# A change to a kernel

A Trainium2 kernel in raw Bass. Each change is traced through the code before it is run; then its result is given, and at the end why.

## The inputs

The reference program's inputs, by name, type and shape:

~~~text
x: float32 [100000, 64]
src: int32 [25000]
dst: int32 [25000]
edge_attr_64: float32 [25000, 64]
L0_gnn_W1: float32 [64, 64]
L0_gnn_b1: float32 [64]
L0_gnn_W2: float32 [64, 64]
L0_gnn_b2: float32 [64]
L1_gnn_W1: float32 [64, 64]
L1_gnn_b1: float32 [64]
L1_gnn_gamma1: float32 [64]
L1_gnn_beta1: float32 [64]
L1_gnn_W2: float32 [64, 64]
L1_gnn_b2: float32 [64]
L1_gnn_gamma2: float32 [64]
L1_gnn_beta2: float32 [64]
L1_gnn_W3: float32 [64, 64]
L1_gnn_b3: float32 [64]
L1_gnn_gamma3: float32 [64]
L1_gnn_beta3: float32 [64]
~~~

## The kernel

This version passes the check below. Parts that the changes do not touch are left out, as marked.

~~~python
import concourse.bass as bass
from concourse import mybir
from contextlib import ExitStack
F32 = mybir.dt.float32
F16 = mybir.dt.float16
I32 = mybir.dt.int32
ACT = mybir.ActivationFunctionType
ALU = mybir.AluOpType
AX = mybir.AxisListType
P = 128
N, E, F = 100000, 25000, 64
HYPER = 3125
# ... lines 13 to 15 left out
NC = -(-N // CHUNK)
NP = NC * CHUNK
SLOTS = 4
KEPT = 36
KEPT_G = 28
LOAD_LEAD = 3
GW = F + 1
SPILLED = (-(-(NC - KEPT) // 2), (NC - KEPT) // 2)
TAIL_P = (N - (NC - 1) * CHUNK) // G
COLS = NC * G
DUMMY = NP
TILES = -(-E // P)
LANES = 7
STEPS = TILES // LANES
ROUNDS = STEPS // SLOTS
DEPTH = 2
WINDOWS = STEPS // DEPTH
TURN_CHUNKS = NC // ROUNDS
REACH = DEPTH - 1
EP = TILES * P
# ... lines 36 to 42 stand in the diff
def node_chunks(table, rows=NP):
    return table[0:rows, :].rearrange("(c p g) f -> c p (g f)", p=P, g=G)
def window_of(i, b):
    return i * (SLOTS // DEPTH) + b // DEPTH
def chunk_of(view, c):
    return view[bass.ds(c, 1), :, :].rearrange("a p n -> (a p) n")
class Net:
    def __init__(self, nc, ctx, early_ctx, args):
        self.nc, self.args = nc, args
        def sb(name, shape, dt=F32):
            return ctx.enter_context(nc.sbuf_tensor(name, shape, dt))
        def early(name, shape, dt=F32):
            return early_ctx.enter_context(nc.sbuf_tensor(name, shape, dt))
# ... lines 56 to 66 left out
        self.hyper1 = dram("hyper1_rows", (HROWS, HW))
        self.hyper2 = dram("hyper2_rows", (HROWS, HW))
        self.src_padded = dram("src_padded", (TILES, P), I32)
        self.dst_padded = dram("dst_padded", (TILES, P), I32)
        self.same_dst = dram("same_dst", (TILES, P, P))
        self.summed = dram("summed_rows", (STEPS, P, LANES * F))
        self.src_idx = sb("src_idx", [P, TILES], I32)
        self.dst_idx = sb("dst_idx", [P, TILES], I32)
        self.bounds = sb("bounds", [1, 2], I32)
# ... lines 76 to 79 left out
        self.part = sb("part", [P, 1])
# ... lines 81 to 87 left out
        self.before = early("before", [P, P])
        self.src_f = early("src_f", [P, TILES])
        self.dst_f = early("dst_f", [P, TILES])
        self.light = early("light", [P, TILES])
        self.clip_idx = early("clip_idx", [P, TILES], I32)
        self.light_idx = early("light_idx", [P, TILES], I32)
# ... lines 94 to 97 left out
def wait_alone(engine, sem, value, net):
    engine.wait_ge(sem, value)
    engine.sem_inc(net.passed, 1)
class Chain:
    def __init__(self, engine, sem, base=0):
        self.engine, self.sem, self.base, self.n = engine, sem, base, 0
    def __call__(self, instruction):
        self.n += 1
        instruction.then_inc(self.sem, 1)
        self.engine.wait_ge(self.sem, self.base + self.n)
def load_tables(net):
    nc, a = net.nc, net.args
    with ExitStack() as ctx:
        def sb(name, shape, dt=F32):
            return ctx.enter_context(nc.sbuf_tensor(f"load_{name}", shape, dt))
        def sem(name):
            return ctx.enter_context(nc.semaphore(f"load_{name}"))
# ... lines 115 to 120 left out
        step_no = sb("step_no", [P, TILES])
        light_no = sb("light_no", [P, TILES])
        flags = sb("flags", [1, 2])
        far_equal = sb("far_equal", [P, TILES - REACH])
# ... lines 125 to 138 left out
        with nc.Block() as block:
            @block.sync
            def _(sp):
# ... lines 142 to 154 left out
                for name, table in (("src", net.src_padded), ("dst", net.dst_padded)):
                    sp.dma_start(table[0:P, :], rows[name][:, 0, :]).then_inc(padded_out, 16)
                    sp.dma_start(table[P:TILES, :], rows[name][0:ROWS2, 1, :]).then_inc(padded_out, 16)
                sp.wait_ge(padded_out, 64)
            @block.scalar
            def _(act):
                act.wait_ge(zero_ready, 4)
                small = [(net.conv_w[0][:, :], a["L0_gnn_W1"]), (net.conv_w[1][:, :], a["L0_gnn_W2"])]
                for i, name in enumerate(("L0_gnn_b1", "L0_gnn_b2")):
                    small.append((net.conv_b[i][:, :], a[name].rearrange("(o f) -> o f", o=1).broadcast_to([P, F])))
                for i in range(3):
                    for h in range(2):
                        part = slice(h * F, (h + 1) * F)
                        small.append((net.gcn_w[i][part, part], a[f"L1_gnn_W{i + 1}"]))
                        for table, name in ((net.gcn_b, "b"), (net.gamma, "gamma"), (net.beta, "beta")):
                            small.append((table[part, i:i + 1], a[f"L1_gnn_{name}{i + 1}"].rearrange("(f o) -> f o", o=1)))
                for dst, src in small:
                    act.dma_start(dst, src).then_inc(weights_in, 16)
                act.dma_start(net.hyper1.rearrange("(p r) f -> p (r f)", p=P), zero[:, 0:HROWS // P * HW]).then_inc(net.prepared, 16)
                act.dma_start(net.hyper2.rearrange("(p r) f -> p (r f)", p=P), zero[:, 0:HROWS // P * HW]).then_inc(net.prepared, 16)
# ... lines 175 to 179 left out
            def _(pool):
# ... lines 181 to 189 left out
                nc.gpsimd.affine_select(out=net.ident[:, :], in_=net.ident[:, :], compare_op=ALU.not_equal, fill=1.0,
                                        base=0, pattern=[[-1, P]], channel_multiplier=1).then_inc(consts_ready, 1)
                step(nc.gpsimd.memset(net.before[:, :], 1.0))
                nc.gpsimd.affine_select(out=net.before[:, :], in_=net.before[:, :], compare_op=ALU.is_gt, fill=0.0,
                                        base=0, pattern=[[-1, P]], channel_multiplier=1).then_inc(consts_ready, 1)
                step(nc.gpsimd.memset(net.pair_mean[:, :], 0.0))
                for off in (-F, 0, F):
                    step(nc.gpsimd.affine_select(out=net.pair_mean[:, :], in_=net.pair_mean[:, :],
                                                 compare_op=ALU.not_equal, fill=0.5, base=off,
                                                 pattern=[[-1, P]], channel_multiplier=1))
                nc.gpsimd.iota(net.part[:, :], pattern=[[0, 1]], base=0, channel_multiplier=1,
                               allow_small_or_imprecise_dtypes=True).then_inc(consts_ready, 1)
                nc.gpsimd.iota(step_no[:, :], pattern=[[1, STEPS], [0, LANES]], base=1, channel_multiplier=0,
                               allow_small_or_imprecise_dtypes=True).then_inc(consts_ready, 1)
                nc.gpsimd.iota(chunk_end[:, :], pattern=[[CHUNK, NC]], base=CHUNK, channel_multiplier=0,
                               allow_small_or_imprecise_dtypes=True).then_inc(consts_ready, 1)
                nc.gpsimd.iota(window_no[:, :, :], pattern=[[0, NC], [1, WINDOWS]], base=1, channel_multiplier=0,
                               allow_small_or_imprecise_dtypes=True).then_inc(consts_ready, 1)
            @block.vector
            def _(dve):
# ... lines 210 to 219 left out
                for name, table in (("src", net.src_f), ("dst", net.dst_f)):
                    step(nc.vector.tensor_copy(table[:, :], cols[name][:, 0:TILES]))
                step(nc.vector.tensor_copy(net.src_idx[:, :], net.src_f[:, :]))
                step(nc.vector.tensor_scalar(net.light[:, :], net.dst_f[:, :], float(HYPER), None, ALU.is_lt))
                step(nc.vector.tensor_scalar(net.clip_idx[:, :], net.dst_f[:, :], float(HYPER - 1), None, ALU.min))
                step(nc.vector.tensor_tensor(far_equal[:, :], net.dst_f[:, 0:TILES - REACH], net.dst_f[:, REACH:TILES], ALU.is_equal))
                step(nc.vector.tensor_reduce(far_any[:, :], far_equal[:, :], AX.X, ALU.max))
                step(nc.vector.tensor_tensor(last_tile[:, 1:2], last_tile[:, 1:2], far_any[:, :], ALU.max))
                step(nc.vector.tensor_reduce(lowest[:, :], net.dst_f[:, :].rearrange("p (m t) -> p m t", m=WINDOWS), AX.X, ALU.min))
# ... lines 229 to 234 left out
                step(nc.vector.tensor_copy(net.bounds[:, :], flags[:, :]))
# ... lines 236 to 242 left out
            def _(pe):
                pe.wait_ge(consts_ready, 8)
                pe.wait_ge(rows_ready, 3)
                for name in ("src", "dst"):
                    nc.tensor.transpose(cols[name][:, 0:P], rows_f[name][:, 0, :], net.ident[:, :]).then_inc(cols_ready, 1)
                    nc.tensor.transpose(cols[name][:, P:TILES], rows_f[name][0:ROWS2, 1, :],
# ... lines 249 to 259 left out
def count_nodes(net):
    nc = net.nc
    half = COLS // 2
    with ExitStack() as ctx:
        def sb(name, shape, dt=F32):
            return ctx.enter_context(nc.sbuf_tensor(f"count_{name}", shape, dt))
        def sem(name):
            return ctx.enter_context(nc.semaphore(f"count_{name}"))
        iota_col = sb("iota_col", [P, COLS], F16)
        iota_part = sb("iota_part", [P, P], F16)
        ints = [sb(f"ints{i}", [P, TILES], I32) for i in range(3)]
        col_f = {n: sb(f"{n}_col", [P, TILES]) for n in ("src", "dst")}
        part_f = {n: sb(f"{n}_part", [P, TILES]) for n in ("src", "dst")}
        hot_col = {n: [sb(f"{n}_hot_col{u}", [P, COLS], F16) for u in range(LANES)] for n in ("src", "dst")}
        minus_part = [sb(f"minus_{n}_part", [P, TILES]) for n in ("dst", "src")]
        distance = [sb(f"distance{k}", [P, 2, LANES, P], F16) for k in range(2)]
        hot_part = [sb(f"hot_part{k}", [P, 2, LANES, P], F16) for k in range(2)]
        light_part = sb("light_part", [P, P], F16)
        one = sb("one", [P, 1])
        nothing = sb("nothing", [P, 512], F16)
        dst_row = [sb(f"dst_row{i}", [P, LANES, P], I32) for i in range(2)]
        same = [sb(f"same{i}", [P, LANES, P]) for i in range(2)]
        earlier = [sb(f"earlier{i}", [P, LANES, P]) for i in range(2)]
# ... lines 283 to 289 stand in the diff
        names = ("dst", "src", "light")
        counts = {n: [ctx.enter_context(nc.psum_tensor(f"{n}_count{h}", [P, 512], F32)) for h in range(2)] for n in names}
        iotas_ready, hots_ready, hots_used = sem("iotas_ready"), sem("hots_ready"), sem("hots_used")
        light_hot, light_used, counted = sem("light_hot"), sem("light_used"), sem("counted")
        part_step = sem("part_step")
        rows_in = [sem("rows_in0"), sem("rows_in1")]
        rows_used = sem("rows_used")
        same_out = [sem("same_out0"), sem("same_out1")]
        dve_step, earlier_ready, earlier_used, degree_ready, root_ready = sem("dve_step"), sem("earlier_ready"), sem("earlier_used"), sem("degree_ready"), sem("root_ready")
        scalars_ready, scalars_out = sem("scalars_ready"), sem("scalars_out")
        dst_rows = net.dst_padded.rearrange("(i u) k -> i u k", u=LANES)
        same_dst = net.same_dst.rearrange("(i u) p k -> i p u k", u=LANES)
        with nc.Block() as block:
            @block.gpsimd
            def _(pool):
                nc.gpsimd.iota(iota_col[:, :], pattern=[[1, COLS]], base=0, channel_multiplier=0,
                               allow_small_or_imprecise_dtypes=True).then_inc(iotas_ready, 1)
                nc.gpsimd.iota(iota_part[:, :], pattern=[[1, P]], base=0, channel_multiplier=0,
# ... lines 308 to 313 stand in the diff
                    for k in range(2):
                        pool.wait_ge(rows_used, 2 * i + (k + 1))
                        pool.wait_ge(earlier_used, 2 * i)
                        nc.gpsimd.tensor_tensor(earlier[k][:, :, :], same[k][:, :, :],
                                                net.before[:, :].rearrange("p (o k) -> p o k", o=1).broadcast_to([P, LANES, P]),
                                                ALU.mult).then_inc(earlier_ready, 1)
            @block.sync
            def _(sp):
                def load_rows(i):
                    for k in range(2):
                        sp.wait_ge(rows_used, 2 * i + k - 1)
                        sp.dma_start(dst_row[k][:, :, :],
                                     dst_rows[bass.ds(2 * i + k, 1), :, :].broadcast_to([P, LANES, P])).then_inc(rows_in[k], 16)
# ... lines 327 to 332 left out
                with sp.Fori(X_PIECES + 1, STEPS // 2) as i:
# ... lines 334 to 337 left out
            def _(act):
                def part_hots(i, k):
                    act.wait_ge(part_step, 4 * i)
                    for n in range(2):
                        for u in range(LANES):
                            last = nc.scalar.activation(distance[k][:, n, u, :], iota_part[:, :], ACT.Abs,
                                                        bias=minus_part[n][:, bass.ds(2 * LANES * i + (LANES * k + u), 1)])
                    last.then_inc(part_step, 1)
                    act.wait_ge(part_step, 4 * i + (2 * k + 1))
                    if k or not isinstance(i, int):
                        act.wait_ge(hots_used, 2 * LANES * i + LANES * (k - 1))
                    nc.scalar.activation(hot_part[k][:, :, :, :], distance[k][:, :, :, :], ACT.Relu, scale=-1.0, bias=one[:, :]
                                         ).then_inc(part_step, 1)
                def store_same(i, k):
# ... lines 352 to 358 stand in the diff
                with act.Fori(1, STEPS // 2) as i:
                    for k in range(2):
                        part_hots(i, k)
                        store_same(i, k)
                for k in range(2):
                    act.wait_ge(same_out[k], 16 * (STEPS // 2))
                act.wait_ge(degree_ready, 1)
                nc.scalar.activation(net.dinv[:, :], net.dinv[:, :], ACT.Sqrt).then_inc(root_ready, 1)
                act.wait_ge(scalars_ready, 1)
                act.dma_start(net.node_scalars.rearrange("(c p g) o -> p c (g o)", p=P, g=G),
                              pairs[:, :, :].rearrange("p (c g) o -> p c (g o)", g=G)).then_inc(scalars_out, 16)
                act.wait_ge(scalars_out, 16)
            @block.vector
            def _(dve):
                step = Chain(dve, dve_step)
                for name, table in (("src", net.src_f), ("dst", net.dst_f)):
                    step(nc.vector.tensor_copy(ints[0][:, :], table[:, :]))
                    step(nc.vector.tensor_scalar(ints[1][:, :], ints[0][:, :], 11, 4, ALU.logical_shift_right, ALU.logical_shift_left))
                    step(nc.vector.tensor_scalar(ints[2][:, :], ints[0][:, :], G - 1, None, ALU.bitwise_and))
                    step(nc.vector.tensor_tensor(col_f[name][:, :], ints[1][:, :], ints[2][:, :], ALU.add))
                    step(nc.vector.tensor_scalar(ints[1][:, :], ints[0][:, :], 4, P - 1, ALU.logical_shift_right, ALU.bitwise_and))
# ... lines 380 to 386 stand in the diff
                                                col_f[name][:, bass.ds(t, 1)], None, ALU.is_equal).then_inc(hots_ready, 1)
                def compare(i, k, sent):
                    dve.wait_ge(rows_in[k], 16 * i + 16)
                    dve.wait_ge(same_out[k], sent)
                    col = dst_cols[:, bass.ds(2 * i + k, 1), :].rearrange("p a u -> p (a u)")
                    nc.vector.tensor_tensor(same[k][:, :, :], dst_row[k][:, :, :],
                                            col.rearrange("p (u o) -> p u o", o=1).broadcast_to([P, LANES, P]),
                                            ALU.is_equal).then_inc(rows_used, 1)
                def sum_earlier(s, k):
                    dve.wait_ge(earlier_ready, s + 1)
                    nc.vector.tensor_reduce(earlier_cols[:, bass.ds(s, 1), :].rearrange("p a u -> p (a u)"),
                                            earlier[k][:, :, :], AX.X, ALU.add).then_inc(earlier_used, 1)
                dst_cols = net.dst_f[:, :].rearrange("p (i u) -> p i u", u=LANES)
# ... lines 400 to 403 left out
                with dve.Fori(0, STEPS // 2 - 1) as i:
# ... lines 405 to 410 left out
                compare(STEPS // 2 - 1, 1, 16 * (STEPS // 2 - 1))
                for u in range(LANES):
                    dve.wait_ge(hots_used, TILES - 2 * LANES + u + 1)
                    one_hots(TILES - LANES + u, u)
                for k in range(2):
                    sum_earlier(STEPS - 2 + k, k)
                dve.wait_ge(earlier_used, STEPS)
                dve.wait_ge(hots_used, TILES)
                n_light = dve.value_load(net.bounds[0:1, 0:1], min_val=1, max_val=STEPS)
                with dve.Fori(0, n_light * LANES) as i:
                    dve.wait_ge(light_used, i)
                    nc.vector.tensor_scalar(hot_col["src"][0][:, :], iota_col[:, :],
                                            col_f["src"][:, bass.ds(i, 1)], None, ALU.is_equal).then_inc(light_hot, 1)
                    nc.vector.tensor_scalar(light_part[:, :], iota_part[:, :],
                                            part_f["src"][:, bass.ds(i, 1)], net.light[:, bass.ds(i, 1)],
                                            ALU.is_equal, ALU.mult).then_inc(light_hot, 1)
                step(nc.vector.tensor_scalar(first[:, :], n_earlier[:, :], 0.0, None, ALU.is_equal))
# ... lines 428 to 438 stand in the diff
                    part = slice(h * half, (h + 1) * half)
                    step(nc.vector.tensor_scalar(net.dinv[:, part], counts["dst"][h][:, 0:half], 1.0, None, ALU.add))
                    step(nc.vector.tensor_copy(members[:, part], counts["src"][h][:, 0:half]))
                    step(nc.vector.tensor_tensor(far[:, part], members[:, part], counts["light"][h][:, 0:half], ALU.subtract))
                dve.engine_nop().then_inc(degree_ready, 1)
                step(nc.vector.tensor_scalar(members[:, :], members[:, :], 1.0, None, ALU.max))
                step(nc.vector.reciprocal(inverse, members[:, :]))
                nc.vector.tensor_tensor(net.far_share[:, :], far, inverse, ALU.mult).then_inc(scalars_ready, 1)
                dve.wait_ge(root_ready, 1)
# ... lines 448 to 454 stand in the diff
                with pe.Fori(0, STEPS // 2) as i:
                    for k in range(2):
                        pe.wait_ge(part_step, 4 * i + (2 * k + 2))
                        for u in range(LANES):
                            pe.wait_ge(hots_ready, 4 * LANES * i + 2 * (LANES * k + u + 1))
                            for n, name in enumerate(("dst", "src")):
                                for h in range(2):
                                    last = nc.tensor.matmul(counts[name][h][:, 0:half], hot_part[k][:, n, u, :],
                                                            hot_col[name][u][:, h * half:(h + 1) * half], start=False, stop=False)
                            last.then_inc(hots_used, 1)
                n_light = pe.value_load(net.bounds[0:1, 0:1], min_val=1, max_val=STEPS)
                with pe.Fori(0, n_light * LANES) as i:
# ... lines 467 to 475 left out
def nodes_to_hyperedges(net, stage, sems):
# ... lines 477 to 479 left out
    with ExitStack() as ctx:
        def sb(name, shape, dt=F32):
            return ctx.enter_context(nc.sbuf_tensor(f"h{stage}_{name}", shape, dt))
# ... lines 483 to 486 left out
        same = sb("same", [P, LANES, P])
        sums = ctx.enter_context(nc.psum_tensor(f"h{stage}_sums", [P, 512], F32))
        idx_ready, gathered, same_in, act_in, act_out, msg_ready, sums_ready, summed_ready, added = (sems[n][0] for n in
# ... lines 490 to 492 left out
        def light_rounds(engine):
            n = engine.value_load(net.bounds[0:1, 0:1], min_val=1, max_val=STEPS)
# ... lines 495 to 501 left out
        with nc.Block() as block:
            @block.sync
            def _(sp):
                if stage == 0:
                    zero_conv(sp, net, CONV_PIECES // 2, CONV_PIECES)
                tiles = net.same_dst.rearrange("(i u) p k -> i p u k", u=LANES)
                loop, first = light_rounds(sp)
                with loop as i:
                    r = i + first
                    sp.wait_ge(sums_ready, r)
                    sp.dma_start(same[:, :, :], tiles[bass.ds(i, 1), :, :, :].rearrange("a p u k -> (a p) u k")).then_inc(same_in, 16)
                if stage == 0:
                    sp.wait_ge(net.prepared, 16 * (4 + X_PIECES + CONV_PIECES))
# ... lines 515 to 520 stand in the diff
                    for u in range(LANES):
                        at = bass.IndirectOffsetOnAxis(ap=src_i[:, u:u + 1], axis=0)
                        pool.indirect_dma_start(out=got[:, u, :], out_offset=None, in_=source[:, :], in_offset=at).then_inc(gathered, 16)
                        if stage == 1:
# ... lines 525 to 534 stand in the diff
                with loop as i:
                    r = i + first
                    step = Chain(dve, dve_step, i * n_steps)
                    wait_alone(dve, added, 16 * LANES * r, net)
                    nc.vector.tensor_copy(src_i[:, :], tiles_of(net.src_idx, i)).then_inc(idx_ready, 1)
                    nc.vector.tensor_copy(to_i[:, :], tiles_of(net.light_idx, i)).then_inc(idx_ready, 1)
                    light = tiles_of(net.light, i)
                    dve.wait_ge(gathered, 16 * LANES * r + 16 * LANES)
                    if stage == 0:
                        step(nc.vector.tensor_reduce(mean[:, :], got[:, :, :], AX.X, ALU.add))
                        step(nc.vector.tensor_scalar(mean[:, :], mean[:, :], 1.0 / F, None, ALU.mult))
                        step(nc.vector.tensor_tensor(got[:, :, :], got[:, :, :], over_features(mean[:, :]), ALU.subtract))
                        step(nc.vector.tensor_tensor(work[:, :, :], got[:, :, :], got[:, :, :], ALU.mult))
                        nc.vector.tensor_reduce(scale[:, :], work[:, :, :], AX.X, ALU.add).then_inc(act_in, 1)
# ... lines 549 to 552 left out
                    else:
                        dve.wait_ge(scal_in, 16 * LANES * i + 16 * LANES)
                        step(nc.vector.tensor_tensor(work[:, :, :], over_tiles(net.e1_last[:, :]), scal[:, :, 0:1].broadcast_to([P, LANES, F]), ALU.mult))
                        step(nc.vector.tensor_tensor(got[:, :, :], got[:, :, :], work[:, :, :], ALU.add))
                        step(nc.vector.tensor_tensor(got[:, :, :], got[:, :, :], scal[:, :, 1:2].broadcast_to([P, LANES, F]), ALU.mult))
                        step(nc.vector.tensor_tensor(got[:, :, :], got[:, :, :], over_tiles(net.conv_b[0][:, :]), ALU.add))
# ... lines 559 to 584 left out
def hyperedges_to_nodes(net, stage, sems):
# ... lines 586 to 589 left out
    with ExitStack() as ctx:
        def sb(name, shape, dt=F32):
            return ctx.enter_context(nc.sbuf_tensor(f"n{stage}_{name}", shape, dt))
# ... lines 593 to 596 left out
        same, earlier = sb("same", [P, LANES, P]), sb("earlier", [P, LANES, P])
        n_earlier, row, dummy = sb("n_earlier", [P, LANES]), sb("row", [P, LANES]), sb("dummy", [P, 1])
        turned = ctx.enter_context(nc.psum_tensor(f"n{stage}_turned", [P, 1024], F32))
        product = ctx.enter_context(nc.psum_tensor(f"n{stage}_product", [P, 512], F32))
        last_in, idx_ready, to_ready, gathered, row_in, row_used = (sems[n][0] for n in
            ("n_last_in", "n_idx_ready", "n_to_ready", "n_gathered", "n_row_in", "n_row_used"))
        mean_ready, turned_ready, mean_t_ready, product_ready, summed_ready, added, scal_in = (sems[n][0] for n in
# ... lines 604 to 607 left out
        def light_rounds(engine):
            n = engine.value_load(net.bounds[0:1, 0:1], min_val=1, max_val=STEPS)
# ... lines 610 to 614 left out
        with nc.Block() as block:
# ... lines 616 to 626 left out
            def _(pool):
                loop, first = light_rounds(pool)
                with loop as i:
# ... lines 630 to 639 left out
                    for u in range(LANES):
                        pool.indirect_dma_start(out=target[:, :], out_offset=bass.IndirectOffsetOnAxis(ap=to_i[:, u:u + 1], axis=0),
                                                in_=summed[:, u * F:(u + 1) * F], in_offset=None, compute_op=ALU.add).then_inc(added, 16)
                        wait_alone(pool, added, 16 * LANES * r + 16 * (u + 1), net)
            @block.vector
            def _(dve):
                step = Chain(dve, dve_step)
                step(nc.vector.tensor_scalar(dummy[:, :], net.part[:, :], float(DUMMY), None, ALU.add))
# ... lines 648 to 655 left out
                step(nc.vector.tensor_copy(last_row[:, :], product[:, 0:F]))
                assert step.n == before_loop
                with loop as i:
                    r = i + first
                    step = Chain(dve, dve_step, i * n_steps + before_loop)
                    wait_alone(dve, added, 16 * LANES * r, net)
# ... lines 662 to 669 left out
                    step(nc.vector.tensor_reduce(n_earlier[:, :], earlier[:, :, :], AX.X, ALU.add))
                    step(nc.vector.tensor_scalar(n_earlier[:, :], n_earlier[:, :], 0.0, None, ALU.is_equal))
                    step(nc.vector.tensor_scalar(row[:, :], src, dummy[:, :], None, ALU.subtract))
                    step(nc.vector.tensor_tensor(row[:, :], row[:, :], n_earlier[:, :], ALU.mult))
                    nc.vector.tensor_scalar(to_i[:, :], row[:, :], dummy[:, :], None, ALU.add).then_inc(to_ready, 1)
# ... lines 675 to 686 left out
                    nc.vector.tensor_copy(summed[:, :], product[:, 0:LANES * F]).then_inc(summed_ready, 1)
            @block.tensor
            def _(pe):
                def through_w(n, tiles, to_sum):
# ... lines 691 to 695 left out
                    for u in range(tiles):
                        last = nc.tensor.matmul(product[:, u * F:(u + 1) * F], mean_t[:, u * P:(u + 1) * P],
# ... lines 698 to 704 left out
def chunk_ticks(engine, *stages, peeled=1, spills=True, kept=KEPT):
    last_lag = max(lag for _, lag in stages)
    turn = kept // SLOTS if spills else NC // SLOTS
    def ticks(i, at, k_range=range(SLOTS)):
        for k in k_range:
            for step, lag in stages:
                n = SLOTS * at + k - lag
                if 0 <= n < NC:
                    step(SLOTS * i + (k - lag), n % SLOTS, i + (n // SLOTS - at), n < kept)
    for i in range(peeled):
        ticks(i, i)
    with engine.Fori(peeled, turn) as i:
        ticks(i, turn - 1)
    if spills:
        for i in range(turn, turn + peeled):
            ticks(i, i)
        with engine.Fori(turn + peeled, NC // SLOTS) as i:
            ticks(i, turn + peeled)
    ticks(NC // SLOTS, NC // SLOTS, range(1 + last_lag))
# ... lines 724 to 728 left out
def norm_nodes(net):
    nc = net.nc
    with ExitStack() as ctx:
        def sb(name, shape, dt=F32):
            return ctx.enter_context(nc.sbuf_tensor(f"ln_{name}", shape, dt))
        def sem(name):
            return ctx.enter_context(nc.semaphore(f"ln_{name}"))
# ... lines 736 to 758 left out
        def ticks(engine, *stages):
            chunk_ticks(engine, *stages, peeled=2, spills=False)
        with nc.Block() as block:
# ... lines 762 to 774 left out
            def _(pool):
                for k in range(2):
                    nc.gpsimd.memset(far_share[k][:, :], 1.0).then_inc(ones_ready, 1)
                def deviation(c, k, i, kept):
                    pool.wait_ge(mean_ready, c + 1)
                    wait_chunks(pool, h_ready, 0, c - (SLOTS - 1))
                    nc.gpsimd.tensor_tensor(dev[k][:, :, :], xt[k][:, :, :], over_features(mean[k][:, :]), ALU.subtract).then_inc(dev_ready, 1)
# ... lines 782 to 786 left out
            def _(dve):
# ... lines 788 to 791 left out
                step(nc.vector.tensor_tensor(to_rows[:, :, :], to_rows[:, :, :], over_nodes(b2_row[:, :]), ALU.add))
                assert step.n == constants
                def add(c, k, i, kept):
# ... lines 795 to 797 left out
                    nc.vector.tensor_tensor(flat(xt[k]), flat(xt[k]), far_ps[k % 2][:, :], ALU.add).then_inc(x_ready, 1)
                    dve.wait_ge(x_ready, c + 1)
                    step(nc.vector.tensor_reduce(mean[k][:, :], xt[k][:, :, :], AX.X, ALU.add))
                    nc.vector.tensor_scalar(mean[k][:, :], mean[k][:, :], 1.0 / F, None, ALU.mult).then_inc(mean_ready, 1)
                def variance(c, k, i, kept):
                    dve.wait_ge(sq_ready, c + 1)
                    nc.vector.tensor_reduce(var[k][:, :], sq[k % 2][:, :, :], AX.X, ALU.add).then_inc(var_ready, 1)
# ... lines 805 to 809 left out
                ticks(dve, (scales, 5), (variance, 4), (add, 2))
            @block.tensor
            def _(pe):
                def turn(c, k, i, kept):
# ... lines 814 to 816 left out
                def far_rows(c, k, i, kept):
                    pe.wait_ge(shares_ready, c + 1)
                    wait_chunks(pe, x_ready, 0, c - 1)
                    for half in range(2):
                        part = slice(half * 512, (half + 1) * 512)
                        last = nc.tensor.matmul(far_ps[k % 2][:, part], shares[k % 2][:, :],
                                                flat(to_rows)[:, part], start=True, stop=True)
                    last.then_inc(far_ready, 1)
                pe.wait_ge(dve_step, constants)
                ticks(pe, (turn, 0), (far_rows, 1))
# ... lines 827 to 852 left out
def gather_edges(net, layer, sems):
    nc = net.nc
    with ExitStack() as ctx:
        def sb(name, shape, dt=F32):
            return ctx.enter_context(nc.sbuf_tensor(f"e{layer}_{name}", shape, dt))
        src_i = [sb(f"src_i{b}", [P, LANES], I32) for b in range(SLOTS)]
        same = [sb(f"same{b}", [P, LANES, P]) for b in range(SLOTS)]
# ... lines 860 to 865 left out
        steps, rounds = layer * STEPS, layer * ROUNDS
        src_cols = net.src_idx[:, :].rearrange("p (m u q) -> p m u q", u=LANES, q=DEPTH)
        same_dst = net.same_dst.rearrange("(m u q) p k -> m q p u k", u=LANES, q=DEPTH)
        with nc.Block() as block:
            @block.sync
            def _(sp):
                v_parts, y_parts = (t.rearrange("(s a b) f -> s a (b f)", s=STEPS, a=64) for t in (net.v[0:NP, :], net.y))
# ... lines 873 to 883 left out
                sp.wait_ge(v_copied, 16 * STEPS * (layer + 1))
# ... lines 885 to 941 left out
def normalise_and_gather(net, layer, sems, affine, g_kept):
    nc = net.nc
    with ExitStack() as ctx:
        def sb(name, shape, dt=F32):
            return ctx.enter_context(nc.sbuf_tensor(f"g{layer}_{name}", shape, dt))
        src_i = [sb(f"src_i{b}", [P, LANES], I32) for b in range(SLOTS)]
        same = [sb(f"same{b}", [P, LANES, P]) for b in range(SLOTS)]
# ... lines 949 to 958 left out
        steps, rounds = layer * STEPS, layer * ROUNDS
# ... lines 960 to 983 left out
        with nc.Block() as block:
# ... lines 985 to 1015 left out
            def _(dve):
# ... lines 1017 to 1019 left out
                def work(i, kept):
                    step = Chain(dve, norm_step, (i + past * ROUNDS) * steps_of_round)
                    def edge_step(b):
# ... lines 1023 to 1028 left out
                        nc.vector.tensor_tensor(summed[b][:, :, :], summed[b][:, :, :], edge_offset[:, :, :], ALU.add).then_inc(summed_ready, 1)
                        if not (isinstance(i, int) and i == ROUNDS - 1):
                            take_src(i + 1, b)
                    def chunk(j):
# ... lines 1033 to 1041 left out
                        nc.vector.tensor_tensor(v_out[q][:, :, :], v_out[q][:, :, :], node_offset[q][:, :, :], ALU.add).then_inc(v_ready, 1)
# ... lines 1043 to 1048 left out
            def _(act):
# ... lines 1050 to 1056 left out
                def work(i, kept):
# ... lines 1058 to 1061 left out
                    def chunk(j):
                        if j < TURN_CHUNKS - 1:
                            offsets(i, j + 1)
                        elif not (isinstance(i, int) and i == ROUNDS - 1):
# ... lines 1066 to 1090 left out
def add_and_transform(net, layer, sems, stats, out_kept):
    nc = net.nc
    final = layer == 2
    n_kept = KEPT if final else KEPT_G
    with ExitStack() as ctx:
        def sb(name, shape, dt=F32):
            return ctx.enter_context(nc.sbuf_tensor(f"t{layer}_{name}", shape, dt))
# ... lines 1098 to 1104 left out
        if not final:
# ... lines 1106 to 1110 left out
        add_in, added, loaded, out_stored = sems["add_in"], sems["added"], sems["loaded"], sems["z_stored"]
# ... lines 1112 to 1114 left out
        steps, rounds = layer * STEPS, layer * ROUNDS
        chunks, halves = layer * NC, 2 * layer * NC
        def z_half(c, k, h, kept):
            if kept and final:
# ... lines 1119 to 1124 left out
        with nc.Block() as block:
            @block.sync
            def _(sp):
# ... lines 1128 to 1131 left out
                with sp.Fori(1, ROUNDS) as i:
                    for b in range(SLOTS):
                        for u in range(LANES):
                            sp.wait_ge(added[u], 16 * SLOTS * i + 16 * (steps + b + 1 - SLOTS))
                        stage(i, b)
            @block.gpsimd
            def _(pool):
                unsorted = pool.value_load(net.bounds[0:1, 1:2], min_val=0, max_val=1)
# ... lines 1140 to 1142 left out
                def add(i, b):
# ... lines 1144 to 1146 left out
                    for u in reversed(range(LANES)):
                        if u < LANES - 1:
                            pool.wait_ge(added[u + 1], (before + 16) * unsorted)
                        else:
                            pool.wait_ge(added[0], before * unsorted)
                        wait_alone(pool, added[u], before, net)
                        pool.indirect_dma_start(out=net.v[:, :], out_offset=bass.IndirectOffsetOnAxis(ap=dst_i[b][:, u:u + 1], axis=0),
                                                in_=to_add[b][:, u, :], in_offset=None, compute_op=ALU.add).then_inc(added[u], 16)
                with pool.Fori(0, ROUNDS) as i:
                    for b in range(SLOTS):
                        take_dst(i, b)
                        add(i, b)
                for u in range(LANES):
                    pool.wait_ge(added[u], 16 * (steps + STEPS))
            @block.vector
            def _(dve):
# ... lines 1163 to 1182 left out
                chunk_ticks(dve, (scale, 0), (count, 3), *([] if final else [(back_rows, 3)]), kept=n_kept)
            @block.tensor
            def _(pe):
                def turn(c, k, i, kept):
# ... lines 1187 to 1190 left out
                        t = nc.tensor.transpose(t_ps[j // 4][:, j % 4 * P:(j % 4 + 1) * P],
                                                rows[k][:, 2 * j:2 * j + 2, :].rearrange("p g f -> p (g f)"), net.ident[:, :])
                        if j % 4 == 3:
                            t.then_inc(t_ready, 1)
                def product(c, k, i, kept):
                    for h in range(2):
                        wait_chunks(pe, z_ready, halves, 2 * c + (h - 1))
                        pe.wait_ge(turned_ready, 2 * c + (halves + h + 1))
                        nc.tensor.matmul(m_ps[h][:, :], net.gcn_w[layer][:, :],
                                         turned[k % 2][:, h * 512:(h + 1) * 512], start=True, stop=True).then_inc(m_ready, 1)
                def back(c, k, i, kept):
                    pe.wait_ge(z_ready, 2 * c + (halves + 2))
                    wait_chunks(pe, g_ready, chunks, c - 1)
# ... lines 1204 to 1210 stand in the diff
                    wait_chunks(act, t_ready, halves, 2 * (c - (SLOTS - 1)))
                    n = act.value_load(net.windows[0:1, bass.ds(c, 1)], min_val=0, max_val=WINDOWS)
                    for u in range(LANES):
                        act.wait_ge(added[u], n * (16 * DEPTH) + 16 * steps)
                    act.dma_start(rows[k][:, :, :].rearrange("p g f -> p (g f)"), chunk_of(v, c)).then_inc(loaded[k], 16)
                def copy(c, k, i, kept):
                    wait_chunks(act, m_ready, halves, 2 * (c - 1))
                    for h in range(2):
                        part = slice(h * 512, (h + 1) * 512)
                        act.wait_ge(t_ready, 2 * c + (halves + h + 1))
                        nc.scalar.activation(turned[k % 2][:, part], t_ps[h][:, :], ACT.Copy).then_inc(turned_ready, 1)
                def relu(c, k, i, kept):
                    if not final:
                        wait_chunks(act, counted, halves, 2 * (c - 1))
                        wait_chunks(act, back_ready, chunks, c - 1)
                    elif not kept:
# ... lines 1227 to 1232 left out
                    if final and not kept:
# ... lines 1234 to 1238 left out
                chunk_ticks(act, (load, 0), (copy, LOAD_LEAD), (relu, LOAD_LEAD + 1), *([] if final else [(store, LOAD_LEAD + 2)]),
                            peeled=2, kept=n_kept)
                for k in range(2):
                    act.wait_ge(out_stored[k], 16 * (stored_before[k] + (SPILLED[k] if final else NC // 2 + (k < NC % 2))))
def batch_norm_factors(net, layer, sems, stats, factor, offset, affine):
    nc = net.nc
    with ExitStack() as ctx:
        def sb(name, shape, dt=F32):
            return ctx.enter_context(nc.sbuf_tensor(f"f{layer}_{name}", shape, dt))
# ... lines 1248 to 1251 left out
        final = layer == 2
        diagonal = sb("diagonal", [F, 2 * F])
        affine_ps = ctx.enter_context(nc.psum_tensor(f"f{layer}_affine_ps", [P, 512], F32))
        with nc.Block() as block:
            @block.vector
            def _(dve):
# ... lines 1258 to 1260 left out
                nc.vector.scalar_tensor_tensor(out=moments[:, 1:2], in0=mv[:, 0:1], scalar=mv[:, 0:1], in1=mv[:, 1:2],
                                               op0=ALU.mult, op1=ALU.add).then_inc(moments_ready, 1)
# ... lines 1263 to 1265 left out
                nc.vector.tensor_tensor(var[:, :], mixed[:, 1:2], square[:, :], ALU.subtract).then_inc(var_ready, 1)
# ... lines 1267 to 1270 left out
                step(nc.vector.tensor_tensor(offset[:, :], net.beta[:, layer:layer + 1], offset[:, :], ALU.subtract))
                assert step.n == 8
                if not final:
                    for n, column in enumerate((factor, offset)):
# ... lines 1275 to 1279 left out
            def _(pe):
                pe.wait_ge(moments_ready, layer + 1)
                nc.tensor.matmul(mixed[:, 0:2], net.pair_mean[:, :], moments[:, :], start=True, stop=True).then_inc(mixed_ready, 1)
                if not final:
# ... lines 1284 to 1289 left out
def normalise(net, layer, sems, factor, offset, out, z_kept):
    nc = net.nc
    with ExitStack() as ctx:
        def sb(name, shape, dt=F32):
            return ctx.enter_context(nc.sbuf_tensor(f"b{layer}_{name}", shape, dt))
# ... lines 1295 to 1304 left out
        with nc.Block() as block:
            @block.sync
            def _(sp):
# ... lines 1308 to 1313 left out
                chunk_ticks(sp, (load, 0))
            @block.scalar
            def _(act):
# ... lines 1317 to 1323 left out
                chunk_ticks(act, (norm, 0))
            @block.tensor
            def _(pe):
                def turn(c, k, i, kept):
# ... lines 1328 to 1332 left out
                chunk_ticks(pe, (turn, 0))
            @block.vector
            def _(dve):
                def finish(c, k, i, kept):
# ... lines 1337 to 1339 left out
                    nc.vector.tensor_tensor(rows[k][:, :, :], got, rows[k][:, :, :], ALU.add).then_inc(rows_ready, 1)
                chunk_ticks(dve, (finish, 0))
            @block.gpsimd
            def _(pool):
# ... lines 1344 to 1353 left out
                chunk_ticks(pool, (store, 0))
                for k in range(SLOTS):
                    pool.wait_ge(stored[k], 16 * (slot_rounds(k) + (k == 0)))
def build_network(nc, args, out, upto=99):
    with ExitStack() as ctx:
        early_ctx = ExitStack()
        net = Net(nc, ctx, early_ctx, args)
        def sems(names, n):
            return {name: [ctx.enter_context(nc.semaphore(f"{name}{k}")) for k in range(n)] for name in names}
# ... lines 1363 to 1379 left out
        node_sems = sems(("add_in",), SLOTS) | sems(("added",), LANES)
# ... lines 1381 to 1411 left out
~~~

## The check

Each version is built for the chip and then run in the instruction-level simulator with its race detector on. The run must end, and the outputs must be finite and agree with the reference within bounds. A version can fail by a data race, a semaphore race, a deadlock, NaN or inf, wrong values, a read of memory that it has not written, or a refusal by the build. The simulator fills memory that was never written with NaN and refuses most reads of bytes that still belong to an earlier tile.

## Change 1, to the kernel above

~~~diff
--- before.py
+++ after.py
@@ -36,7 +36,7 @@
 PAD_NODE = NP - 1
 ROWS2 = TILES - P
 HDUMMY = HYPER
-HROWS = 26 * P
+HROWS = 32 * P
 X_PIECES = 10
 CONV_PIECES = 20
 HW = F + 1
@@ -283,7 +283,7 @@
         n_earlier = sb("n_earlier", [P, TILES])
         first = sb("first", [P, TILES])
         row = sb("row", [P, TILES])
-        dummy = sb("dummy", [P, 1])
+        dummy = sb("dummy", [P, TILES])
         lane_dummy = sb("lane_dummy", [P, TILES])
         members = sb("members", [P, COLS])
         pairs = sb("pairs", [P, COLS, 2])
@@ -308,6 +308,8 @@
                                allow_small_or_imprecise_dtypes=True).then_inc(iotas_ready, 1)
                 nc.gpsimd.memset(nothing[:, :], 0.0).then_inc(iotas_ready, 1)
                 nc.gpsimd.memset(one[:, :], 1.0).then_inc(iotas_ready, 1)
+                nc.gpsimd.iota(dummy[:, :], pattern=[[0, STEPS], [P, LANES]], base=HDUMMY, channel_multiplier=1,
+                               allow_small_or_imprecise_dtypes=True).then_inc(iotas_ready, 1)
                 nc.gpsimd.iota(lane_dummy[:, :], pattern=[[0, WINDOWS], [P, LANES], [0, DEPTH]], base=DUMMY, channel_multiplier=1,
                                allow_small_or_imprecise_dtypes=True).then_inc(iotas_ready, 1)
                 with pool.Fori(0, STEPS // 2) as i:
@@ -352,7 +354,7 @@
                     act.wait_ge(rows_used, 2 * i + (k + 1))
                     act.dma_start(same_dst[bass.ds(2 * i + k, 1), :, :, :].rearrange("a p u k -> (a p) u k"),
                                   same[k][:, :, :]).then_inc(same_out[k], 16)
-                act.wait_ge(iotas_ready, 7)
+                act.wait_ge(iotas_ready, 8)
                 for k in range(2):
                     part_hots(0, k)
                     store_same(0, k)
@@ -380,7 +382,7 @@
                     step(nc.vector.tensor_copy(part_f[name][:, :], ints[1][:, :]))
                 for minus, name in zip(minus_part, ("dst", "src")):
                     nc.vector.tensor_scalar(minus[:, :], part_f[name][:, :], -1.0, None, ALU.mult).then_inc(iotas_ready, 1)
-                dve.wait_ge(iotas_ready, 7)
+                dve.wait_ge(iotas_ready, 8)
                 def one_hots(t, u):
                     for name in ("dst", "src"):
                         nc.vector.tensor_scalar(hot_col[name][u][:, :], iota_col[:, :],
@@ -428,11 +430,10 @@
                 step(nc.vector.tensor_tensor(row[:, :], net.dst_f[:, :], lane_dummy[:, :], ALU.subtract))
                 step(nc.vector.tensor_tensor(row[:, :], row[:, :], first[:, :], ALU.mult))
                 step(nc.vector.tensor_tensor(net.dst_idx[:, :], row[:, :], lane_dummy[:, :], ALU.add))
-                step(nc.vector.tensor_scalar(dummy[:, :], net.part[:, :], float(HDUMMY), None, ALU.add))
-                step(nc.vector.tensor_scalar(row[:, :], net.dst_f[:, :], dummy[:, :], None, ALU.subtract))
+                step(nc.vector.tensor_tensor(row[:, :], net.dst_f[:, :], dummy[:, :], ALU.subtract))
                 step(nc.vector.tensor_tensor(row[:, :], row[:, :], first[:, :], ALU.mult))
                 step(nc.vector.tensor_tensor(row[:, :], row[:, :], net.light[:, :], ALU.mult))
-                step(nc.vector.tensor_scalar(net.light_idx[:, :], row[:, :], dummy[:, :], None, ALU.add))
+                step(nc.vector.tensor_tensor(net.light_idx[:, :], row[:, :], dummy[:, :], ALU.add))
                 dve.wait_ge(counted, 1)
                 far, inverse = pairs[:, :, 0], pairs[:, :, 1]
                 for h in range(2):
@@ -448,7 +449,7 @@
                 step(nc.vector.reciprocal(net.dinv[:, :], net.dinv[:, :]))
             @block.tensor
             def _(pe):
-                pe.wait_ge(iotas_ready, 7)
+                pe.wait_ge(iotas_ready, 8)
                 for n in names:
                     for h in range(2):
                         last = nc.tensor.matmul(counts[n][h][:, :], nothing[:, 0:P], nothing[:, :], start=True, stop=False)
@@ -515,6 +516,7 @@
             @block.gpsimd
             def _(pool):
                 loop, first = light_rounds(pool)
+                one_by_one = pool.value_load(net.bounds[0:1, 1:2], min_val=0, max_val=1)
                 with loop as i:
                     r = i + first
                     wait_alone(pool, idx_ready, 2 * r + 2, net)
@@ -525,10 +527,15 @@
                             pool.indirect_dma_start(out=scal[:, u, :], out_offset=None, in_=net.node_scalars[:, :],
                                                     in_offset=at).then_inc(scal_in, 16)
                     wait_alone(pool, summed_ready, r + 1, net)
-                    for u in range(LANES):
+                    order = [*range(0, LANES, 2), *range(1, LANES, 2)]
+                    for n, u in enumerate(order):
+                        if u == 1:
+                            wait_alone(pool, added, 16 * LANES * r + 16 * n, net)
+                        elif n > 0:
+                            wait_alone(pool, added, 16 * LANES * r + one_by_one * (16 * n), net)
                         pool.indirect_dma_start(out=table[:, :], out_offset=bass.IndirectOffsetOnAxis(ap=to_i[:, u:u + 1], axis=0),
                                                 in_=summed[:, u, :], in_offset=None, compute_op=ALU.add).then_inc(added, 16)
-                        wait_alone(pool, added, 16 * LANES * r + 16 * (u + 1), net)
+                    wait_alone(pool, added, 16 * LANES * (r + 1), net)
             @block.vector
             def _(dve):
                 loop, first = light_rounds(dve)
@@ -1204,7 +1211,7 @@
                     for j in range(G // 2):
                         t = nc.tensor.transpose(b_ps[k % 2][:, j * P:(j + 1) * P], z_out[k % 2][:, j * P:(j + 1) * P], net.ident[:, :])
                     t.then_inc(back_ready, 1)
-                chunk_ticks(pe, (turn, 0), (product, 1), *([] if final else [(back, 2)]), kept=n_kept)
+                chunk_ticks(pe, (turn, 0), *([] if final else [(back, 2)]), (product, 1), kept=n_kept)
             @block.scalar
             def _(act):
                 def load(c, k, i, kept):
~~~

### Trace

1. Hunks in order.
- `HROWS` goes from 26*P to 32*P: the shapes of `hyper1` and `hyper2`, and the slice `zero[:, 0:HROWS // P * HW]`.
- `dummy` in `count_nodes` becomes [P, TILES].
- A pool `iota` fills it and increments `iotas_ready`.
- The act, dve and pe waits on `iotas_ready` go from 7 to 8.
- The DVE computation of `dummy` goes, and two `tensor_scalar` become `tensor_tensor`.
- `nodes_to_hyperedges`: pool loads `bounds[0:1, 1:2]`, the scatter-adds run even lanes then odd lanes, and the waits on `added` change.
- `add_and_transform`: PE stage order becomes turn, back, product.

2. Constants: E = 25000 gives TILES = 196, STEPS = 28, WINDOWS = 14. The 49 chunks behind the 12 turns use G = 16, consistent with the shifts 11 and 4 in `count_nodes`.

3. Is the hyper table large enough? The new dummy rows are 3125 + 128*u + p, at most 3125 + 768 + 127 = 4020, and HROWS is now 4096. With the old 3328 rows lanes 2 to 6 would have run out of bounds. The zeroing covers the new rows through the same constant: 32 * 65 = 2080 columns per partition instead of 1690. The declaration of `zero` is among the left-out lines, so its width cannot be checked here. The view `"(p r) f -> p (r f)"` gives 2080 columns on the DRAM side, which matches the slice.

4. Iota shape: pattern `[[0, STEPS], [P, LANES]]` names 28 * 7 = 196 elements for a [P, 196] output. `step_no` in `load_tables` takes the same two-level form over the same shape. Tile 7s + u gets 3125 + 128u + p. Do the light rounds take tiles in that order? `tiles_of` is left out, but `same_dst` is read there as `"(i u) p k -> i p u k"`, so lane u of round i is tile 7i + u, and the lane offsets agree. The values stay below 2^24, so fp32 holds them exactly.

5. Count of `iotas_ready`: pool gives iota_col, iota_part, nothing, one, dummy, lane_dummy = 6; the two `minus_part` writes give 2; the total is 8. A wait for 8 therefore needs every increment. Act, dve and pe each use 8 in the printed lines. DVE's two minus writes precede its own wait, and pool issues its six before any wait, so no cycle arises.

6. Reads of `dummy`: DVE reads it long after `dve.wait_ge(iotas_ready, 8)`, which orders the pool write ahead. Both operands are SBUF, start at partition 0 and have shape [P, TILES]. The arithmetic is (dst - dummy) * first * light + dummy: either dst exactly or dummy exactly. Each instruction goes through `step`, so the same-engine read after write is covered by a semaphore. Removing one chained step lowers `dve_step` by one; the waits of that Chain count from its own n, and no printed line elsewhere in `count_nodes` waits on it. The growth of 780 bytes per partition is small.

7. The scatter-adds. `order` is [0, 2, 4, 6, 1, 3, 5]. Flag 0, round r:
- lane 0 is issued; lanes 2, 4, 6 wait `added` >= 112r, already met after the previous round;
- lane 1 (n = 4) waits 112r + 64, which only the four full increments together reach;
- lanes 3 and 5 wait 112r again, and the closing wait asks 112(r + 1).

Round 0 has values 0, 64, 112; round 1 has 112, 176, 224. Flag 1: waits 16, 32, 48, 64, 80, 96 and 112 above the base, one DMA at a time.

8. Can different increments meet a wait? The Trainium skill's DMA page warns that two DMAs sharing a semaphore can fill an intermediate count. Here 64 and 112 are the sum of everything issued so far, so no partial mixture reaches them. The repeated 112r waits guard nothing and were met earlier. With flag 1 only one DMA is outstanding at each wait. DVE's `wait_alone(dve, added, 16 * LANES * r, net)` also lands on a full total, and protects `to_i` and `summed`.

9. Do concurrent accumulates touch one row? The same skill page says an accumulate beside another access of the same bytes loses updates. The even group holds tiles 7i, 7i+2, 7i+4, 7i+6; the odd group holds +1, +3, +5. So tiles at distance 2 or more must share no destination when the flag is 0. `far_equal` compares `dst_f[:, 0:TILES - REACH]` with `dst_f[:, REACH:TILES]`, REACH = 1: equality 128 edges apart sets the flag. In sorted edges a destination spanning tiles t and t+2 contains all of t+1 and so trips that test. How unsortedness enters `flags` is in left-out lines; the name `unsorted` and its use in `add_and_transform`, where lanes two tiles apart run together, ask for the same property. Adjacent tiles lie in opposite groups, separated by the wait at u = 1, and rounds by the closing wait.

10. Rows that are not first or not light: 128u + p differs per lane and partition, so no collision inside a group or inside one DMA. This is what the wider dummy was for. Real rows are below 3125, so they never meet dummies.

11. `one_by_one` is loaded on pool from `bounds`, written in `load_tables` before its block ends; the load in `add_and_transform` has the same form. The wait adds a runtime value times a constant to a runtime r. The scatter-adds' `wait_alone` calls keep seven increments of `net.passed` per round: six in the loop and one after.

12. PE order. At tick c it is now turn(c), back(c-2), product(c-1). `back(c-2)` waits `z_ready` 2(c-2) + 2 = 2c - 2; product(c-1) with h = 1 waits 2(c-1) + 0 = 2c - 2, the same value. That needs relu(c-2), hence product(c-2), issued at tick c-1. First trip c = 2: back(0) needs `z_ready` 2, from product(0) of tick 1. Middle c = 20: back(18) needs 38, from product(18) at tick 19. Last: c = 49 runs back(47) then product(48); c = 50 runs back(48).

13. Does back's other wait now block product in a cycle? `g_ready` at c-3 means back_rows up to chunk c-4, fed by back(c-4) at PE tick c-2. DVE handles it at its tick c-1, after scale(c-1). Act's relu(c-2) comes at act tick c+2, after load(c+2), which wants turn(c-2), and after copy(c-1), which wants turn(c-1) and product(c-3). None needs product(c-1). Relu(c-2) wants `back_ready` c-3, that is back(c-4): issued. The store lines are left out; store(c-4) runs at act tick c+1, again without product(c-1).

14. Memory under the reorder: back reads `z_out[k % 2]` after `z_ready`, and relu's reuse waits `back_ready`. Product writes `m_ps[h]` behind its own `z_ready` wait. No bank is shared between `b_ps` and `m_ps`, and no wait was dropped.

15. Weighing: no fault appears. The riskiest new access is the concurrent accumulate into `table`; it is closed by `if u == 1: wait_alone(pool, added, 16 * LANES * r + 16 * n, net)` together with the per-lane `dummy`. What stays open is the unseen width of `zero` and the unseen sortedness test. The forecast is a pass.

Verdict before the run: it passes the check (chance of passing: 84 in 100).

### Result

The version passed the check.

## Why change 1 passed

A near version failed with a data race:

~~~text
RaceCondition: Single-core race (core 0)
READ(hyper1_rows) without proper synchronization with prior op WRITE(hyper1_rows) that updates h_added0 to 16, but this READ only waited on h_added0 >= 0. Both are SDMA packets (numbered per (queue, engine) ring, over the whole run, in the order their producers registered them): prior is packet #7 on SWDGE queue 0 (qPoolDynamic) engine 0; current is packet #8 on SWDGE queue 0 (qPoolDynamic) engine 0: same ring (engine 0), but no packet from #7 up to (not including) #8 carries DMB, and a bit on the later packet itself orders nothing before it. Remedy: DMB on the earlier packet (or one between t [cut]
[cut]
~~~

From that version to this one (the hunks that bear on the fault; 3 others are left out):

~~~diff
--- before.py
+++ after.py
@@ -37,5 +37,5 @@
 ROWS2 = TILES - P
 HDUMMY = HYPER
-HROWS = 26 * P
+HROWS = 32 * P
 X_PIECES = 10
 CONV_PIECES = 20
@@ -284,5 +284,5 @@
         first = sb("first", [P, TILES])
         row = sb("row", [P, TILES])
-        dummy = sb("dummy", [P, 1])
+        dummy = sb("dummy", [P, TILES])
         lane_dummy = sb("lane_dummy", [P, TILES])
         members = sb("members", [P, COLS])
@@ -309,4 +309,6 @@
                 nc.gpsimd.memset(nothing[:, :], 0.0).then_inc(iotas_ready, 1)
                 nc.gpsimd.memset(one[:, :], 1.0).then_inc(iotas_ready, 1)
+                nc.gpsimd.iota(dummy[:, :], pattern=[[0, STEPS], [P, LANES]], base=HDUMMY, channel_multiplier=1,
+                               allow_small_or_imprecise_dtypes=True).then_inc(iotas_ready, 1)
                 nc.gpsimd.iota(lane_dummy[:, :], pattern=[[0, WINDOWS], [P, LANES], [0, DEPTH]], base=DUMMY, channel_multiplier=1,
                                allow_small_or_imprecise_dtypes=True).then_inc(iotas_ready, 1)
@@ -429,9 +431,8 @@
                 step(nc.vector.tensor_tensor(row[:, :], row[:, :], first[:, :], ALU.mult))
                 step(nc.vector.tensor_tensor(net.dst_idx[:, :], row[:, :], lane_dummy[:, :], ALU.add))
-                step(nc.vector.tensor_scalar(dummy[:, :], net.part[:, :], float(HDUMMY), None, ALU.add))
-                step(nc.vector.tensor_scalar(row[:, :], net.dst_f[:, :], dummy[:, :], None, ALU.subtract))
+                step(nc.vector.tensor_tensor(row[:, :], net.dst_f[:, :], dummy[:, :], ALU.subtract))
                 step(nc.vector.tensor_tensor(row[:, :], row[:, :], first[:, :], ALU.mult))
                 step(nc.vector.tensor_tensor(row[:, :], row[:, :], net.light[:, :], ALU.mult))
-                step(nc.vector.tensor_scalar(net.light_idx[:, :], row[:, :], dummy[:, :], None, ALU.add))
+                step(nc.vector.tensor_tensor(net.light_idx[:, :], row[:, :], dummy[:, :], ALU.add))
                 dve.wait_ge(counted, 1)
                 far, inverse = pairs[:, :, 0], pairs[:, :, 1]
~~~

The weak place is the overlapped scatter-adds into `table`. With flag 0 and r = 0, lane 0 starts without a wait on `added` and lanes 2, 4 and 6 wait only for `added` >= 0, so nothing orders the four. They are safe only if they name different rows.

In the near version `dummy` is [P, 1]. Every edge that is not first or not light, in any lane, then goes to row 3125 + p. The message reports a read of `hyper1_rows` behind an unfinished write, having "only waited on h_added0 >= 0", on neighbouring packets #7 and #8. That is likely lanes 0 and 2 meeting on one dummy row; the message does not name the lanes.

Here `pattern=[[0, STEPS], [P, LANES]]` with `base=HDUMMY` gives lane u the rows 3125 + 128u + p, at most 4020, and `HROWS = 32 * P` = 4096 holds them. Adjacent tiles are parted by the wait of 112r + 64 at `u == 1`; `one_by_one` serialises the rest when its flag is set.

The rule is in the Trainium skill's DMA page: an accumulate reads its destination and writes it later, with nothing holding the bytes between, so overlapping ones need the earlier semaphore. The unchanged kernel also used one shared dummy column, but waited for `16 * (u + 1)` after every lane.

On a chip. No chip run of this version is shown, and a pass in the simulator leaves that open.

The trace in hindsight. The forecast was right. Step 10, with step 9, decided it: distinct dummy rows per lane, and real rows kept apart by the flag.

Step 3 is false in "lanes 2 to 6 would have run out of bounds". Lane 1 spans 3253 to 3380, and 3328 rows end at 3327, so lanes 1 to 6 would.

The width of `zero` (step 3) and how unsorted edges enter `flags` (step 9) rested on left-out lines. So did "No bank is shared between `b_ps` and `m_ps`" in step 14, whose declarations are not printed. The pass settles these for the tested input; the flag-1 path may not have run.

To carry over. When waits between accumulating scatters are dropped, check the padding rows as well as the real ones: each DMA in flight together needs its own dummy rows, and the table must be long enough to hold them.
